# A change to a kernel

A Trainium2 kernel in raw Bass. Each change is traced through the code before it is run; then its result is given, and at the end why.

## The inputs

From the reference program:

~~~python
kernel_name = 'mk_gnn_resnorm_d4_gnn_r16_126f6d'
~~~

The reference program's inputs, by name, type and shape:

~~~text
x: float32 [6250, 128]
src: int32 [100000]
dst: int32 [100000]
L0_gnn_Wq: float32 [128, 128]
L0_gnn_Wk: float32 [128, 128]
L0_gnn_Wv: float32 [128, 128]
L0_gnn_Wo: float32 [128, 128]
L0_gnn_bo: float32 [128]
L0_gnn_W1: float32 [256, 128]
L0_gnn_b1: float32 [256]
L0_gnn_W2: float32 [128, 256]
L0_gnn_b2: float32 [128]
L0_gnn_bn1_w: float32 [128]
L0_gnn_bn1_b: float32 [128]
L0_gnn_bn2_w: float32 [128]
L0_gnn_bn2_b: float32 [128]
L1_gnn_Wq: float32 [128, 128]
L1_gnn_bq: float32 [128]
L1_gnn_Wk: float32 [128, 128]
L1_gnn_bk: float32 [128]
L1_gnn_Wv: float32 [128, 128]
L1_gnn_bv: float32 [128]
L1_gnn_Wskip: float32 [128, 128]
L1_gnn_bskip: float32 [128]
L1_gnn_Wbeta: float32 [384, 1]
L2_gnn_W1: float32 [128, 100]
L2_gnn_b1: float32 [100]
L2_gnn_W2: float32 [100, 100]
L2_gnn_b2: float32 [100]
L2_gnn_W3: float32 [100, 100]
L2_gnn_b3: float32 [100]
L2_gnn_W4: float32 [100, 128]
L2_gnn_b4: float32 [128]
L3_gnn_W1a: float32 [128, 256]
L3_gnn_b1a: float32 [256]
L3_gnn_W1b: float32 [256, 256]
L3_gnn_b1b: float32 [256]
L3_gnn_W2a: float32 [256, 256]
L3_gnn_b2a: float32 [256]
L3_gnn_W2b: float32 [256, 128]
L3_gnn_b2b: float32 [128]
~~~

## The kernel

This version passes the check below. Parts that the changes do not touch are left out, as marked.

~~~python
from contextlib import ExitStack
import concourse.bass as bass
from concourse import mybir
P = 128
NODES, EDGES, D = 6250, 100000, 128
BLOCKS = -(-NODES // P)
LAST = NODES - (BLOCKS - 1) * P
TILES = -(-EDGES // P)
GB = 7
GROUPS = BLOCKS // GB
GN = GB * P
HALF = 4
UNROLL = 2 * HALF
TURNS = -(-(TILES + BLOCKS - 1) // UNROLL)
# ... lines 15 to 21 left out
H1, C1 = 4, D // 4
HID = 100
A0 = D + H0 + 1
A1 = D + H1
# ... lines 26 to 32 left out
AX = mybir.AxisListType
ds = bass.ds
# ... lines 35 to 37 left out
WIDE = BLOCKS * WIN
# ... lines 39 to 53 left out
class Memory:
    def __init__(self, nc, ctx):
        def sb(name, n, dt=F32):
            return ctx.enter_context(nc.sbuf_tensor(name, [P, n], dt))
# ... lines 58 to 61 left out
        arena = sb("arena", ARENA)
        self.used = 0
# ... lines 64 to 70 left out
        self.sums = big
        self.gin_sums = big[:, BLOCKS * A0:]
        self.q = big[:, BLOCKS * A0:]
        self.score = big[:, 0:SC]
# ... lines 75 to 77 left out
        self.weight = big[:, 9000:9000 + SC]
        self.x_scratch = split(self.q[:, 5000:5000 + ROWS * (P + 1)], ROWS, P + 1)
        self.feat = take(BLOCKS * P)
        rows = take(UNROLL * 2 * D)
        self.rows = split(rows, UNROLL, 2 * D)
        self.hit = split(take(UNROLL * P), 2, HALF, P)
        self.hitT = split(take(UNROLL * P), 2, HALF, P)
        self.prod = take(HALF * D)
        self.msg = split(take(2 * HALF * A0), 2, HALF, A0)
# ... lines 87 to 92 left out
        self.src = take(COLS, I32)
        self.idx = take(UNROLL, I32)
        self.block = take(COLS, I32)
# ... lines 96 to 98 left out
        self.ring4 = split(take(4 * HALF * 2 * D), 4 * HALF, 2 * D)
        self.idx4 = take(4 * HALF, I32)
        self.hit4 = split(take(4 * HALF * P), 4, HALF, P)
        self.used = 0
# ... lines 103 to 122 left out
        self.used = 0
# ... lines 124 to 135 left out
        self.w, at = {}, 0
# ... lines 137 to 140 left out
        self.column, at = {}, 0
# ... lines 142 to 145 left out
        self.spread, at = {}, 0
# ... lines 147 to 161 left out
        self.gathered = [ctx.enter_context(nc.semaphore(f"gathered{k}")) for k in range(UNROLL)]
        self.gathered_before = 0
        self.stored_before = 0
        self.gathered4 = [ctx.enter_context(nc.semaphore(f"gathered4_{r}")) for r in range(4)]
        self.gathered4_before = 0
        self.pool_stored = [ctx.enter_context(nc.semaphore("pool_stored"))]
        self.ps = ctx.enter_context(nc.psum_tensor("ps", [P, 8 * 512], F32))
    def bank(self, k, n=512):
        return self.ps[:, 512 * k:512 * k + n]
class Where:
    def __init__(self, block, flag):
        self.block, self.flag = block, flag
# ... lines 174 to 199 left out
            def _(sp):
                for s in sems:
                    sp.sem_clear(s)
        self.block = self.ctx.enter_context(nc.Block())
# ... lines 204 to 208 left out
def copies(ap, axis, n):
    ap = ap.unsqueeze(axis)
    shape = list(ap.shape)
    shape[axis] = n
    return ap.broadcast_to(shape)
def group_rows(table, g):
    return table[ds(g * GN, GN), :].rearrange("(b p) f -> p b f", p=P)
def load_blocks(engine, regs, m, first):
    engine.load(regs, m.block[0:1, ds(first, HALF)])
    return [engine.snap(r, min_val=0, max_val=BLOCKS - 1) for r in regs]
def wait(engine, sem, n):
    if not (isinstance(n, int) and n <= 0):
        engine.wait_ge(sem, n)
def registers(nc, engine, name, n=HALF):
    return [engine.alloc_register(f"{name}{k}") for k in range(n)]
def plan(nc, m, t, again=False):
    with Phase(nc, "plan2" if again else "plan", "rows_in params_in made conv ranked compared counted stepped based "
# ... lines 226 to 258 left out
        def _(pool):
            pool.iota(ints[:, 0:COLS], [[1, COLS]], base=0, channel_multiplier=0).then_inc(made, 1)
            pool.iota(ints[:, COLS:COLS + ROWS], [[P, ROWS]], base=0, channel_multiplier=1).then_inc(made, 1)
            pool.memset(m.ones[:, :], 1.0).then_inc(made, 1)
        @block.vector
        def _(dve):
# ... lines 265 to 289 left out
            for j in range(ROWS):
                c = slice(j * P, (j + 1) * P)
                dve.tensor_scalar(m.pick0[:, c], tile_of[:, c], m.tile_id[:, j:j + 1], None, ALU.is_equal).then_inc(picked, 1)
                before = max(j - 1, 0)
# ... lines 294 to 296 left out
            dve.tensor_scalar(block_of, block_of, -float(P), None, ALU.mult).then_inc(based, 1)
            dve.tensor_tensor(m.rows.rearrange("p a b -> p (a b)")[:, 0:COLS], ramp, tile_of, ALU.subtract).then_inc(based, 1)
# ... lines 299 to 302 left out
            for j in range(ROWS):
                c = slice(j * P, (j + 1) * P)
                dve.tensor_tensor(m.local[:, c], m.ps[:, 1024 + j * P:1024 + (j + 1) * P], block_of[:, c], ALU.add).then_inc(done, 1)
                dve.tensor_copy(m.src[:, c], m.ps[:, 2048 + j * P:2048 + (j + 1) * P]).then_inc(done, 1)
        @block.tensor
        def _(pe):
# ... lines 309 to 314 left out
            for j in range(ROWS):
                pe.wait_ge(picked, 2 * (j + 1))
                c = slice(j * P, (j + 1) * P)
                for at, rows in ((1024, m.dst_rows[:, :]), (2048, src_f)):
                    out = m.ps[:, at + j * P:at + (j + 1) * P]
                    mm = pe.matmul(out, rows[:, c], m.pick0[:, c], start=True, stop=(j == 0))
                    if j:
                        mm = pe.matmul(out, rows[:, (j - 1) * P:j * P], m.pick1[:, c], start=False, stop=True)
                    mm.then_inc(drawn, 1)
def gathers(pool, m, table, f, idx_copied, issued, free, gathered):
    with pool.Fori(0, TURNS) as i:
        for h in range(2):
            pool.wait_ge(free, 2 * i + h + 1)
            pool.tensor_copy(m.idx[:, h * HALF:(h + 1) * HALF],
                             m.src[:, ds(i * UNROLL + h * HALF, HALF)]).then_inc(idx_copied, 1)
            pool.wait_ge(idx_copied, 2 * i + h + 1)
            pool.sem_inc(issued, 1)
            for k in range(h * HALF, (h + 1) * HALF):
                pool.indirect_dma_start(m.rows[:, k, 0:f], None, table,
                                        bass.IndirectOffsetOnAxis(m.idx[:, k:k + 1], 0)).then_inc(gathered[k], 16)
def gathers4(pool, m, table, f, idx_copied, issued, free, gathered):
# ... lines 336 to 348 stand in the diff
def hits(dve, m, h, first):
    return dve.tensor_tensor(m.hit[:, h], copies(m.number[:, :], 1, HALF),
                             copies(m.local[:, ds(first, HALF)], 2, P), ALU.is_equal)
def sum_rows(nc, m, tag, table, f, sums, width):
    with Phase(nc, tag, "idx_copied issued free used added hit_ready", m.gathered) as (
            block, idx_copied, issued, free, used, added, hit_ready, *gathered):
        before = m.gathered_before
        m.gathered_before += 16 * TURNS
        @block.gpsimd
        def _(pool):
            gathers(pool, m, table, f, idx_copied, issued, free, gathered)
        @block.tensor
        def _(pe):
            pe.sem_inc(free, 2)
            with pe.Fori(0, TURNS) as i:
                for h in range(2):
                    pe.wait_ge(hit_ready, 2 * i + h + 1)
                    for k in range(HALF):
                        slot = h * HALF + k
                        pe.wait_ge(gathered[slot], before + 16 * i + 16)
                        pe.wait_ge(added, i * UNROLL + slot + 1)
                        pe.matmul(m.bank(slot, f), m.hit[:, h, k, :], m.rows[:, slot, 0:f],
                                  start=True, stop=True).then_inc(used, 1)
                    pe.wait_ge(used, i * UNROLL + (h + 1) * HALF)
                    pe.sem_inc(free, 1)
        @block.vector
        def _(dve):
            regs = registers(nc, dve, tag)
            dve.sem_inc(added, UNROLL)
            with dve.Fori(0, TURNS) as i:
                for h in range(2):
                    hits(dve, m, h, i * UNROLL + h * HALF).then_inc(hit_ready, 1)
                for h in range(2):
                    at = load_blocks(dve, regs, m, i * UNROLL + h * HALF)
                    for k in range(HALF):
                        slot = h * HALF + k
                        to = sums[:, ds(at[k] * width, f)]
                        dve.wait_ge(used, i * UNROLL + slot + 1)
                        dve.wait_ge(added, UNROLL + i * UNROLL + slot)
                        dve.tensor_tensor(to, to, m.bank(slot, f), ALU.add).then_inc(added, 1)
def attend(nc, m, table):
    with Phase(nc, "at0", "idx_copied issued free used added hit_ready turned copied q_ready multiplied "
# ... lines 391 to 393 left out
        before = m.gathered4_before
# ... lines 395 to 397 left out
        def _(pool):
            gathers4(pool, m, table, 2 * D, idx_copied, issued, free, gathered)
        @block.tensor
        def _(pe):
            regs = registers(nc, pe, "at0pe")
            pe.sem_inc(free, 4)
            def products(j, r):
# ... lines 405 to 409 left out
                pe.wait_ge(used, (j + 2) * HALF)
                pe.sem_inc(free, 1)
            def turn(j, r):
                pe.wait_ge(hit_ready, j + 1)
                wait(pe, copied, j - 1)
# ... lines 415 to 417 left out
            def queries(j, h):
                at = load_blocks(pe, regs, m, j * HALF)
                pe.wait_ge(copied, j + 1)
                wait(pe, multiplied, j - 1)
                for k in range(HALF):
                    mm = pe.matmul(m.bank(6 + h)[:, k * P:(k + 1) * P], m.hitT[:, h, k, :],
                                   m.q[:, ds(at[k] * D, D)], start=True, stop=True)
                mm.then_inc(q_ready, 1)
            def half(j, r):
                turn(j + 2, (r + 2) % 4)
                products(j, r)
                queries(j + 2, r % 2)
            pe.sem_inc(used, HALF)
            turn(0, 0)
            turn(1, 1)
            queries(0, 0)
            queries(1, 1)
            for j in range(4):
                half(j, j)
            with pe.Fori(1, TURNS // 2) as i:
                for r in range(4):
                    half(4 * i + r, r)
        @block.scalar
        def _(act):
            def copy(j, h):
                act.wait_ge(turned, j + 1)
                wait(act, q_ready, j - 1)
                act.activation(m.hitT[:, h], m.bank(4 + h).rearrange("p (k n) -> p k n", k=HALF), ACT.Copy).then_inc(copied, 1)
            def exps(j, h):
                act.wait_ge(clipped, j + 1)
# ... lines 448 to 462 stand in the diff
            dve.memset(m.msg[:, :, :, D + H0:A0], 1.0).then_inc(ones_in, 1)
            dve.wait_ge(ones_in, 1)
            dve.sem_inc(added, HALF)
            def half(i, j, h, r, first=False):
                if not first:
                    at = load_blocks(dve, regs, m, (j - 1) * HALF)
                def add(k):
                    if first:
                        return
                    to = m.sums[:, ds(at[k] * A0, A0)]
                    dve.wait_ge(used, j * HALF + k + 1)
                    dve.wait_ge(added, j * HALF + k)
                    dve.tensor_tensor(to, to, m.bank(k, A0), ALU.add).then_inc(added, 1)
                rows = m.ring4[:, r * HALF:(r + 1) * HALF, :]
                dve.wait_ge(q_ready, j + 1)
                dve.wait_ge(gathered[r], before + 64 * i + 64)
                prod = m.prod[:, :].rearrange("p (k n) -> p k n", k=HALF)
                dve.tensor_tensor(prod, rows[:, :, 0:D],
                                  m.bank(6 + h).rearrange("p (k n) -> p k n", k=HALF), ALU.mult).then_inc(multiplied, 1)
                add(0)
                dve.wait_ge(multiplied, j + 1)
                dve.tensor_reduce(raw[:, h], m.prod[:, :].rearrange("p (n c) -> p n c", c=C0), AX.X, ALU.add).then_inc(reduced, 1)
                add(1)
                dve.wait_ge(reduced, j + 1)
# ... lines 487 to 489 left out
                wait(dve, used, j * HALF)
                hits4(dve, m, (r + 2) % 4, (j + 2) * HALF).then_inc(hit_ready, 1)
                add(3)
                dve.wait_ge(weights_ready, j + 1)
                dve.tensor_tensor(m.msg[:, h, :, 0:D].rearrange("p k (n c) -> p k n c", c=C0),
                                  rows[:, :, D:2 * D].rearrange("p k (n c) -> p k n c", c=C0),
                                  copies(m.msg[:, h, :, D:D + H0], 3, C0), ALU.mult).then_inc(weighted, 1)
            hits4(dve, m, 0, 0).then_inc(hit_ready, 1)
            hits4(dve, m, 1, HALF).then_inc(hit_ready, 1)
            half(0, 0, 0, 0, True)
            for j in range(1, 4):
                half(0, j, j % 2, j)
            with dve.Fori(1, TURNS // 2) as i:
                for r in range(4):
                    half(i, 4 * i + r, r % 2, r)
            at = load_blocks(dve, regs, m, (2 * TURNS - 1) * HALF)
            for k in range(HALF):
                to = m.sums[:, ds(at[k] * A0, A0)]
# ... lines 508 to 602 stand in the diff
            with act.Fori(0, TURNS) as i:
                for h in range(2):
                    act.wait_ge(added, i * UNROLL + (h + 1) * HALF)
                    act.activation(m.msg[:, h, :, D:A1],
                                   m.weight[:, ds((i * UNROLL + h * HALF) * H1, HALF * H1)].rearrange("p (k n) -> p k n", n=H1),
                                   ACT.Copy).then_inc(weights_ready, 1)
        @block.vector
# ... lines 610 to 641 stand in the diff
        turned_scores = m.stage_c[:, 0:H1 * P]
        turned_picks = m.stage_a[:, 0:2 * P]
        @block.tensor
        def _(pe):
            for j in range(ROWS):
                c = slice(j * P, (j + 1) * P)
                if j:
                    pe.wait_ge(copied, 2 * j)
                for h in range(H1):
# ... lines 651 to 653 left out
                pe.wait_ge(copied, 2 * (j + 1))
# ... lines 655 to 662 left out
        def _(act):
            for j in range(ROWS):
                act.wait_ge(turned, j + 1)
                if j:
                    act.wait_ge(placed, 2 * j - 1)
                act.activation(turned_scores, m.bank(0), ACT.Copy).then_inc(copied, 1)
                act.activation(turned_picks, m.bank(1, 2 * P), ACT.Copy).then_inc(copied, 1)
        @block.vector
        def _(dve):
            for j in range(ROWS):
                dve.wait_ge(placed, min(2 * (j + 2) - 1, 2 * ROWS - 1))
                dve.tensor_copy(m.srow[:, j], m.bank(2 + j % 2).rearrange("p (h e) -> p h e", h=H1)).then_inc(taken, 1)
# ... lines 675 to 752 left out
        def _(act):
            for j in range(ROWS):
                act.wait_ge(maxed, ROWS + j + 1)
                act.activation(m.srow[:, j], m.srow[:, j], ACT.Exp, scale=float(C1) ** -0.5).then_inc(exped, 1)
# ... lines 757 to 782 left out
def turn_blocks(pe, m, bank, of, rows=P):
# ... lines 784 to 813 left out
def project0(nc, m, t, table):
    with Phase(nc, "pr0", "loaded projected dve_out act_out stage_free zeroed", m.pool_stored) as (
            block, loaded, projected, dve_out, act_out, stage_free, zeroed, stored):
        before = m.stored_before
# ... lines 818 to 820 left out
        def _(sp):
            with sp.Fori(0, GROUPS) as g:
                sp.wait_ge(projected, g * GB + GB)
                sp.dma_start(m.stage_a[:, :], t["xT"][:, ds(g * GN, GN)]).then_inc(loaded, 16)
        @block.tensor
        def _(pe):
            pe.sem_inc(projected, GB)
            with pe.Fori(0, GROUPS) as g:
                pe.wait_ge(loaded, g * 16 + 16)
                for b in range(GB):
                    pe.wait_ge((dve_out, act_out)[b % 2], g * share[b % 2] + b // 2 + 1)
                    pe.matmul(m.bank(b, 3 * D), m.stage_a[:, b * P:(b + 1) * P], m.w["wqkv0"][:, 0, :],
                              start=True, stop=True).then_inc(projected, 1)
# ... lines 834 to 845 left out
        def _(act):
            act.sem_inc(act_out, share[1])
            with act.Fori(0, GROUPS) as g:
                act.wait_ge(stage_free, g + 1)
                for b in range(1, GB, 2):
                    act.wait_ge(projected, g * GB + GB + b + 1)
                    act.activation(m.q[:, ds((g * GB + b) * D, D)], m.bank(b)[:, 0:D], ACT.Copy)
                    act.activation(m.stage_c[:, b * 2 * D:(b + 1) * 2 * D], m.bank(b)[:, D:3 * D], ACT.Copy).then_inc(act_out, 1)
        @block.gpsimd
        def _(pool):
            pool.sem_inc(stage_free, 1)
            with pool.Fori(0, GROUPS) as g:
                pool.wait_ge(dve_out, (g + 2) * share[0])
                pool.wait_ge(act_out, (g + 2) * share[1])
                pool.dma_start(group_rows(table, g), blocks(m.stage_c[:, :], 2 * D)).then_inc(stored, 16)
                pool.wait_ge(stored, before + g * 16 + 16)
                pool.sem_inc(stage_free, 1)
# ... lines 863 to 880 left out
def attend_out(nc, m, t):
    with Phase(nc, "ao0", "loaded inv scaled_in turned copied out done degs rooted2 stats rooted scaled") as (
# ... lines 883 to 886 left out
        def _(sp):
            with sp.Fori(0, GROUPS) as g:
                sp.wait_ge(done, g + 1)
                sp.dma_start(m.stage_c[:, 0:GN], t["xT"][:, ds(g * GN, GN)]).then_inc(loaded, 16)
# ... lines 891 to 912 left out
        def _(pe):
            with pe.Fori(0, GROUPS) as g:
                pe.wait_ge(scaled_in, g + 1)
                turn_blocks(pe, m, 0, m.stage_a).then_inc(turned, 1)
                pe.wait_ge(copied, g + 1)
                feature_product(pe, m, 2, [(m.w["wo"][:, 0, :], m.stage_b)]).then_inc(out, 1)
        @block.scalar
        def _(act):
            with act.Fori(0, GROUPS) as g:
                act.wait_ge(turned, g + 1)
                act.activation(m.stage_b[:, :], m.ps[:, 0:GN], ACT.Copy).then_inc(copied, 1)
            act.wait_ge(degs, 1)
            act.activation(m.norm[:, :], deg, ACT.Sqrt).then_inc(rooted2, 1)
            batch_root(act, m, stats, rooted)
def feed_forward(nc, m):
    with Phase(nc, "ff0", "normed hidden relu0 relu1 out done stats rooted scaled") as (
# ... lines 929 to 931 left out
        def _(act):
            act.sem_inc(done, 1)
            with act.Fori(0, GROUPS) as g:
                act.wait_ge(done, g + 1)
                act.activation(m.stage_a[:, :], m.feat[:, ds(g * GN, GN)], ACT.Identity,
                               bias=m.shift, scale=m.scale).then_inc(normed, 1)
                act.wait_ge(hidden, g * 2 + 1)
                act.activation(act0, m.ps[:, 0:GN], ACT.Relu, bias=m.column["b1"][:, 0:1]).then_inc(relu0, 1)
            batch_root(act, m, stats, rooted)
        @block.tensor
        def _(pe):
            with pe.Fori(0, GROUPS) as g:
                pe.wait_ge(normed, g + 1)
                for o in range(2):
                    feature_product(pe, m, 2 * o, [(m.w["w1"][:, 0, o * P:(o + 1) * P], m.stage_a)]).then_inc(hidden, 1)
                pe.wait_ge(relu0, g + 1)
                pe.wait_ge(relu1, g + 1)
                feature_product(pe, m, 4, [(m.w["w2"][:, 0, :], act0), (m.w["w2"][:, 1, :], act1)]).then_inc(out, 1)
        @block.vector
        def _(dve):
            with dve.Fori(0, GROUPS) as g:
                dve.wait_ge(hidden, g * 2 + 2)
                dve.tensor_scalar(act1, m.ps[:, 1024:1024 + GN], m.column["b1"][:, 1:2], 0.0, ALU.add, ALU.max).then_inc(relu1, 1)
                dve.wait_ge(out, g + 1)
                dve.scalar_tensor_tensor(m.feat[:, ds(g * GN, GN)], m.ps[:, 2048:2048 + GN], m.column["b2"],
# ... lines 957 to 969 stand in the diff
            act.sem_inc(done, 1)
            with act.Fori(0, GROUPS) as g:
                act.wait_ge(done, g + 1)
                act.activation(m.stage_a[:, :], m.feat[:, ds(g * GN, GN)], ACT.Identity,
                               bias=m.shift, scale=m.scale).then_inc(normed, 1)
                take_roots(act, m, root, stats, rooted, g)
                act.wait_ge(lned, g * GB + GB)
                act.activation(m.x[:, ds(g * GN, GN)], m.stage_b[:, :], ACT.Copy).then_inc(xed, 1)
                act.wait_ge(turned2, g + 1)
                act.activation(m.stage_a[:, :], m.ps[:, 1024:1024 + GN], ACT.Copy).then_inc(copied2, 1)
# ... lines 980 to 982 left out
                act.sem_inc(done, 1)
        @block.tensor
        def _(pe):
            pe.sem_inc(evened, 4)
# ... lines 987 to 998 left out
        def _(dve):
            with dve.Fori(0, GROUPS) as g:
                dve.wait_ge(turned, g + 1)
                dve.tensor_tensor(m.stage_b[:, :], m.ps[:, 0:GN], m.x[:, ds(g * GN, GN)], ALU.add).then_inc(added, 1)
                dve.wait_ge(added, g + 1)
# ... lines 1004 to 1008 left out
                    at = (g * GB + b) * D
                    dve.tensor_tensor(m.q[:, ds(at, D)], ps[:, 0:D], bias[:, 0:D], ALU.add).then_inc(evac, 1)
                    dve.tensor_tensor(m.stage_c[:, b * 2 * D:(b + 1) * 2 * D], ps[:, D:3 * D], bias[:, D:3 * D],
                                      ALU.add).then_inc(evac, 1)
                    dve.tensor_tensor(m.feat[:, ds(at, D)], ps[:, 3 * D:4 * D], bias[:, 3 * D:4 * D], ALU.add).then_inc(evac, 1)
        @block.gpsimd
        def _(pool):
# ... lines 1016 to 1024 stand in the diff
            block, vec, gate, stats, summing, rooted, inverted, lned, turned, copied, xed, projected, placed, stored, done):
        root = m.small[:, 330:330 + GB]
        z = blocks(m.small[:, 200:200 + GB * H1], H1)
        logit, beta = m.small[:, 340:340 + GB], m.small[:, 350:350 + GB]
        wbeta = m.spread["wbeta"]
        steps = 11
        @block.vector
        def _(dve):
            dve.tensor_tensor(m.prod[:, 0:D], wbeta[:, 0:D], wbeta[:, 2 * D:3 * D], ALU.add).then_inc(vec, 1)
            dve.tensor_tensor(m.prod[:, D:2 * D], wbeta[:, D:2 * D], wbeta[:, 2 * D:3 * D], ALU.subtract).then_inc(vec, 1)
            dve.sem_inc(done, 1)
            with dve.Fori(0, GROUPS) as g:
                s = blocks(m.sums[:, ds(g * (GB * A1), GB * A1)], A1)
# ... lines 1038 to 1042 left out
                dve.tensor_scalar(z, s[:, :, D:A1], 1e-16, None, ALU.max).then_inc(vec, 1)
# ... lines 1044 to 1046 left out
                dve.tensor_tensor(blocks(a).rearrange("p b (n c) -> p b n c", c=C1),
                                  s[:, :, 0:D].rearrange("p b (n c) -> p b n c", c=C1), copies(z, 3, C1), ALU.mult).then_inc(vec, 1)
                dve.tensor_tensor(blocks(b), blocks(skip), copies(m.prod[:, D:2 * D], 1, GB), ALU.mult).then_inc(vec, 1)
                after(4)
                dve.tensor_tensor(blocks(c), blocks(a), copies(m.prod[:, 0:D], 1, GB), ALU.mult).then_inc(vec, 1)
# ... lines 1052 to 1054 left out
                dve.tensor_reduce(logit, blocks(b), AX.X, ALU.add).then_inc(vec, 1)
# ... lines 1056 to 1059 left out
                dve.tensor_tensor(blocks(c), blocks(c), copies(beta, 2, P), ALU.mult).then_inc(vec, 1)
# ... lines 1061 to 1088 left out
def plan_windows(nc, m, t, x_table):
    with Phase(nc, "pw", "rows_in made vec compared counted picked drawn kept") as (
# ... lines 1091 to 1100 left out
        def _(sp):
            for to, name in ((dst_i, "dst"), (src_i, "src")):
                sp.dma_start(to.rearrange("p (j e) -> p j e", e=P),
                             t[name].rearrange("(j p) e -> p j e", p=P)).then_inc(rows_in, 16)
            sp.dma_start(x_table.rearrange("(b p) f -> p b f", p=P), blocks(m.x[:, :])).then_inc(kept, 16)
            sp.wait_ge(rows_in, 32)
            sp.wait_ge(kept, 16)
        @block.gpsimd
        def _(pool):
            pool.iota(m.wint, [[1, WCOLS]], base=0, channel_multiplier=0).then_inc(made, 1)
            pool.memset(m.zeros, 0.0).then_inc(made, 1)
            pool.memset(m.slots, 0.0).then_inc(made, 1)
# ... lines 1113 to 1181 left out
        def _(pe):
# ... lines 1183 to 1187 left out
            for j in range(ROWS):
                pe.wait_ge(picked, j + 1)
                for k in range(8):
                    rows = (dst_f, src_f)[k // 4]
# ... lines 1192 to 1197 left out
def count_edges(nc, m, adj):
    with Phase(nc, "ce", "hot product moved added cleaned stored0 stored1 stored2 stored3") as (
            block, hot, product, moved, added, cleaned, *stored):
        bank = lambda h, k: m.bank(h * HALF + k, WIDE)
        @block.vector
        def _(dve):
            regs = registers(nc, dve, "cedve", UNROLL)
# ... lines 1205 to 1208 left out
            def half(j, h, at, first=False):
                if not first or j:
                    dve.wait_ge(product, j * HALF)
                for k in range(HALF):
# ... lines 1213 to 1220 left out
                    to = m.slots[:, ds(at[k], WIDE)]
# ... lines 1222 to 1246 left out
        def _(act):
            regs = registers(nc, act, "ceact", 4 * HALF)
            def half(j, h, at=None, whole=None, seen=None):
# ... lines 1250 to 1272 left out
        def _(sp):
            regs = [sp.alloc_register(f"cesp{k}") for k in range(3 * HALF)]
            def half(j, r, first=False):
# ... lines 1276 to 1278 left out
                for k in range(HALF):
                    slot, to_block, to_part = (sp.snap(v, min_val=0, max_val=most) for v, most in
# ... lines 1281 to 1297 left out
def first_parts(nc, m, table):
    with Phase(nc, "fp", "rows_in vec") as (block, rows_in, vec):
        rows = blocks(m.parts[1].bitcast(F32)[:, 0:BLOCKS * HID], HID)
        parts = m.parts[0][:, 0:BLOCKS * 3 * HID].rearrange("p (b t f) -> p b t f", t=3, f=HID)
        @block.sync
        def _(sp):
            sp.dma_start(rows, table.rearrange("(b p) f -> p b f", p=P)).then_inc(rows_in, 16)
            sp.wait_ge(rows_in, 16)
# ... lines 1306 to 1315 left out
def dense(nc, m, tag, adj, kind, f, source, fn=None, target=None, weights=(), biases=(), check=False, out=None):
# ... lines 1317 to 1324 left out
    with Phase(nc, tag, "loaded0 loaded1 loaded2 multiplied checked summed scaled turned copied hidden relued projected vec "
# ... lines 1326 to 1339 left out
        def _(sp):
            def load(b, k, i):
                wait(sp, multiplied, b - 2)
                if check:
                    wait(sp, checked, b - 2)
                rows = adj[b * P:(b + 1) * P, :] if isinstance(b, int) else adj[ds(b * P, P), :]
                sp.dma_start(m.adj[k], rows).then_inc(loaded[k], 16)
                if kind == "gin_end":
                    store(b - 3)
# ... lines 1349 to 1425 left out
        def _(dve):
            def finish(b, k, i):
# ... lines 1428 to 1450 left out
                if kind == "gcn":
                    dve.wait_ge(projected, b + 1)
                    then(dve.tensor_scalar(m.h[:, 0:fn], out_bank[:, 0:fn], here, None, ALU.mult))
                    rows = m.h[:, 0:fn]
# ... lines 1455 to 1458 left out
                if gin:
                    dve.wait_ge(projected, b + 1)
                    then(dve.tensor_tensor(m.h[:, 0:fn], out_bank[:, 0:fn], biases[1], ALU.add))
                    rows = m.h[:, 0:fn]
# ... lines 1463 to 1466 left out
                if end:
# ... lines 1468 to 1478 left out
                    rows = x
                if target is not None:
                    fo = D if end else fn
                    ho = -(-fo // D)
                    to = m.parts[target][:, ds(b * (3 * fo), 3 * fo)].rearrange("p (h t f) -> p h t f", h=ho, t=3)
# ... lines 1484 to 1498 left out
    def _(sp):
        with sp.Fori(0, GROUPS) as g:
            sp.wait_ge(placed, g + 1)
            if xed is not None:
                sp.wait_ge(xed, g + 1)
            sp.sem_inc(done, 1)
            sp.dma_start(group_rows(table, g), blocks(m.sums[:, ds(g * GN, GN)])[:, :, 0:f]).then_inc(stored, 16)
        sp.wait_ge(stored, 16 * GROUPS)
# ... lines 1507 to 1532 left out
        def _(act):
            with act.Fori(0, GROUPS) as g:
                act.wait_ge(turned, g + 1)
                act.activation(m.stage_b[0:HID, :], m.ps[0:HID, 0:GN], ACT.Relu, bias=bias[0:HID, :]).then_inc(relued, 1)
# ... lines 1537 to 1560 left out
        def _(act):
            with act.Fori(0, GROUPS) as g:
                take_roots(act, m, root, stats, rooted, g)
                act.wait_ge(lned, g * GB + GB)
                act.activation(m.x[:, ds(g * GN, GN)], m.stage_b[:, :], ACT.Copy).then_inc(xed, 1)
        @block.sync
        def _(sp):
            with sp.Fori(0, GROUPS) as g:
                sp.wait_ge(placed, g + 1)
                sp.wait_ge(xed, g + 1)
                sp.sem_inc(done, 1)
                sp.dma_start(group_rows(table, g), blocks(m.gin_sums[:, ds(g * GN, GN)])).then_inc(stored, 16)
            sp.wait_ge(stored, 16 * GROUPS)
# ... lines 1574 to 1616 left out
        def _(sp):
            with sp.Fori(0, GROUPS) as g:
                sp.wait_ge(placed, g + 1)
                sp.sem_inc(done, 1)
                sp.dma_start(group_rows(table, g), blocks(m.sums[:, ds(g * 2 * GN, 2 * GN)], 2 * D)).then_inc(stored, 16)
            sp.wait_ge(stored, 16 * GROUPS)
def gin_bank(m, b, n):
    return m.bank(6 + b % 2, n)
def gin_end(nc, m, out):
    with Phase(nc, "gf3", "staged turned copied0 copied1 hidden relu0 relu1 projected vec stats summing rooted inverted lned stored done") as (
# ... lines 1627 to 1663 left out
        def _(dve):
            a, b = m.stage_a[:, :], m.stage_b[:, :]
            with dve.Fori(0, GROUPS) as g:
# ... lines 1667 to 1671 left out
                dve.tensor_tensor(blocks(a), blocks(m.ps[:, 0:GN]), copies(m.spread["b2b"], 1, GB), ALU.add).then_inc(vec, 1)
# ... lines 1673 to 1677 left out
        def _(sp):
            with sp.Fori(0, GROUPS - 1) as g:
                sp.wait_ge(lned, g * GB + GB)
                sp.dma_start(group_rows(out, g), blocks(m.stage_c[:, 0:GN])).then_inc(stored, 16)
                sp.wait_ge(stored, g * 16 + 16)
                sp.sem_inc(done, 1)
            sp.wait_ge(lned, GROUPS * GB)
            first = (GROUPS - 1) * GN
            whole = (GB - 1) * P
            sp.dma_start(out[first:first + whole, :].rearrange("(b p) f -> p b f", p=P),
                         blocks(m.stage_c[:, 0:whole])).then_inc(stored, 16)
            sp.dma_start(out[first + whole:NODES, :], m.stage_c[0:LAST, whole:whole + P]).then_inc(stored, 16)
            sp.wait_ge(stored, 16 * (GROUPS + 1))
def restore(nc, m, x, sums):
    with Phase(nc, "re", "loaded") as (block, loaded):
        @block.sync
        def _(sp):
            sp.dma_start(blocks(m.x[:, :]), x.rearrange("(b p) f -> p b f", p=P)).then_inc(loaded, 16)
            sp.dma_start(blocks(m.sums[:, 0:BLOCKS * P])[:, :, 0:HID],
                         sums.rearrange("(b p) f -> p b f", p=P)).then_inc(loaded, 16)
            sp.wait_ge(loaded, 32)
def clear_sums(nc, m, n):
    with Phase(nc, "cs", "zeroed") as (block, zeroed):
        @block.vector
        def _(dve):
# ... lines 1703 to 1709 stand in the diff
        plan(nc, m, t)
        project0(nc, m, t, tables["kv"])
# ... lines 1712 to 1723 stand in the diff
        first_parts(nc, m, tables["h1"])
        layer = lambda c, w: dict(fn=w.shape[2], weights=[w], biases=[c])
        dense(nc, m, "d1", adj, "gcn", HID, 0, target=1, **layer(m.column["c1"], m.w["g2"]))
        dense(nc, m, "d2", adj, "gcn", HID, 1, target=0, **layer(m.column["c2"], m.w["g3"]))
        dense(nc, m, "d3", adj, "gcn", HID, 0, target=1, **layer(m.column["c3"], m.w["g4"]))
        dense(nc, m, "d4", adj, "gcn_end", D, 1, target=0, biases=[m.spread["c4"]])
        dense(nc, m, "d5", adj, "gin", D, 0, fn=2 * D, target=1, weights=[m.w["w1a"], m.w["w1b"]],
              biases=[m.column["b1a"], m.spread["b1b"]])
        dense(nc, m, "d6", adj, "gin_end", 2 * D, 1, fn=D, weights=[m.w["w2a"], m.w["w2b"]],
              biases=[m.column["b2a"], m.spread["b2b"]], check=True, out=out)
        Phase.flag = m.flag
        plan(nc, m, t, again=True)
        restore(nc, m, tables["x1"], tables["h1"])
        sum_rows(nc, m, "s1", tables["h1"], HID, m.sums, D)
        gcn_step(nc, m, "n1", m.w["g2"], m.column["c1"], HID, tables["h2"])
        sum_rows(nc, m, "s2", tables["h2"], HID, m.sums, D)
        gcn_step(nc, m, "n2", m.w["g3"], m.column["c2"], HID, tables["h3"])
        sum_rows(nc, m, "s3", tables["h3"], HID, m.sums, D)
        gcn_step(nc, m, "n3", m.w["g4"], m.column["c3"], D, tables["h4"])
        sum_rows(nc, m, "s4", tables["h4"], D, m.sums, D)
        gcn_end(nc, m, tables["x"])
        sum_rows(nc, m, "s5", tables["x"], D, m.gin_sums, D)
        gin_step(nc, m, tables["g"])
        sum_rows(nc, m, "s6", tables["g"], 2 * D, m.sums, 2 * D)
        gin_end(nc, m, out)
        Phase.flag = None
# ... lines 1750 to 1785 left out
~~~

## The check

Each version is built for the chip and then run in the instruction-level simulator with its race detector on. The run must end, and the outputs must be finite and agree with the reference within bounds. A version can fail by a data race, a semaphore race, a deadlock, NaN or inf, wrong values, a read of memory that it has not written, or a refusal by the build. The simulator fills memory that was never written with NaN and refuses most reads of bytes that still belong to an earlier tile. The race detector takes semaphore waits and drains, with what follows from them, as order. Queue order serves between TensorE's matmuls and transposes, except in the row-tile case below; on another engine it does not order a compute instruction's write after an earlier compute instruction's read, whatever the distance. It also counts as data races, when nothing orders them, two engines on one PSUM bank and 32-partition quadrant, reads included; two matmuls from different row tiles of one tiling mode into one bank and quadrant; and two Pool instructions in which different Q7 cores both read or both write the same 16 partitions, the cores being counted from each operand's start partition. A wait on an engine's compute instruction covers its earlier compute instructions. Most reads of SBUF or PSUM bytes last written under another tensor's name are refused, padding included.

## Change 1, to the kernel above

~~~diff
--- before.py
+++ after.py
@@ -336,13 +336,14 @@
     with pool.Fori(0, TURNS // 2) as i:
         for r in range(4):
             pool.wait_ge(free, 4 * i + r + 1)
-            pool.tensor_copy(m.idx4[:, r * HALF:(r + 1) * HALF],
-                             m.src[:, ds(i * (4 * HALF) + r * HALF, HALF)]).then_inc(idx_copied, 1)
             pool.wait_ge(idx_copied, 4 * i + r + 1)
             pool.sem_inc(issued, 1)
             for k in range(HALF):
                 pool.indirect_dma_start(m.ring4[:, r * HALF + k, 0:f], None, table,
                                         bass.IndirectOffsetOnAxis(m.idx4[:, r * HALF + k:r * HALF + k + 1], 0)).then_inc(gathered[r], 16)
+def copy_indices(act, m, j, r, issued, idx_copied):
+    wait(act, issued, j - 2)
+    act.activation(m.idx4[:, r * HALF:(r + 1) * HALF], m.src[:, ds(j * HALF, HALF)], ACT.Copy).then_inc(idx_copied, 1)
 def hits4(dve, m, r, first):
     return dve.tensor_tensor(m.hit4[:, r], copies(m.number[:, :], 1, HALF),
                              copies(m.local[:, ds(first, HALF)], 2, P), ALU.is_equal)
@@ -448,15 +449,20 @@
                 wait(act, used, j * HALF)
                 act.activation(m.msg[:, h, :, D:D + H0], raw[:, h].rearrange("p (k n) -> p k n", k=HALF),
                                ACT.Exp, scale=float(C0) ** -0.5).then_inc(weights_ready, 1)
+            copy_indices(act, m, 0, 0, issued, idx_copied)
+            copy_indices(act, m, 1, 1, issued, idx_copied)
+            copy_indices(act, m, 2, 2, issued, idx_copied)
             copy(0, 0)
             copy(1, 1)
-            for j in range(2):
-                exps(j, j)
-                copy(j + 2, j)
-            with act.Fori(1, TURNS) as i:
-                for h in range(2):
-                    exps(2 * i + h, h)
-                    copy(2 * i + h + 2, h)
+            for j in range(4):
+                exps(j, j % 2)
+                copy(j + 2, j % 2)
+                copy_indices(act, m, j + 3, (j + 3) % 4, issued, idx_copied)
+            with act.Fori(1, TURNS // 2) as i:
+                for r in range(4):
+                    exps(4 * i + r, r % 2)
+                    copy(4 * i + r + 2, r % 2)
+                    copy_indices(act, m, 4 * i + r + 3, (r + 3) % 4, issued, idx_copied)
         @block.vector
         def _(dve):
             regs = registers(nc, dve, "at0dve")
@@ -508,95 +514,128 @@
                 dve.wait_ge(used, 2 * TURNS * HALF + k + 1)
                 dve.wait_ge(added, 2 * TURNS * HALF + k)
                 dve.tensor_tensor(to, to, m.bank(k, A0), ALU.add).then_inc(added, 1)
-def score(nc, m, table):
-    with Phase(nc, "sc1", "idx_copied issued free hit_ready turned copied q_ready multiplied reduced", m.gathered) as (
-            block, idx_copied, issued, free, hit_ready, turned, copied, q_ready, multiplied, reduced, *gathered):
-        before = m.gathered_before
-        m.gathered_before += 16 * TURNS
+def score(nc, m, table, edge_values):
+    with Phase(nc, "sc1", "idx_copied issued free hit_ready turned copied q_ready multiplied reduced "
+               "kept0 kept1 kept2 kept3", m.gathered4) as (
+            block, idx_copied, issued, free, hit_ready, turned, copied, q_ready, multiplied, reduced,
+            kept0, kept1, kept2, kept3, *gathered):
+        before = m.gathered4_before
+        m.gathered4_before += 64 * (TURNS // 2)
+        kept = (kept0, kept1, kept2, kept3)
         @block.gpsimd
         def _(pool):
-            gathers(pool, m, table, D, idx_copied, issued, free, gathered)
+            gathers4(pool, m, table, 2 * D, idx_copied, issued, free, gathered)
+        @block.sync
+        def _(sp):
+            def keep(j, r, i):
+                sp.wait_ge(gathered[r], before + 64 * i + 64)
+                sp.dma_start(edge_values[ds(j * P, P), :].rearrange("p (k f) -> p k f", k=HALF),
+                             m.ring4[:, r * HALF:(r + 1) * HALF, D:2 * D]).then_inc(kept[r], 16)
+                if not (isinstance(j, int) and j == 0):
+                    sp.wait_ge(kept[r - 1], 16 * i + (16 if r else 0))
+                    sp.wait_ge(multiplied, j)
+                    sp.sem_inc(free, 1)
+            sp.sem_inc(free, 4)
+            for r in range(4):
+                keep(r, r, 0)
+            with sp.Fori(1, TURNS // 2) as i:
+                for r in range(4):
+                    keep(4 * i + r, r, i)
+            sp.wait_ge(kept[3], 16 * (TURNS // 2))
         @block.tensor
         def _(pe):
             regs = registers(nc, pe, "sc1pe")
-            pe.sem_inc(free, 2)
-            def queries(j, h, first=False):
+            def queries(j, h):
                 pe.wait_ge(hit_ready, j + 1)
-                if not first:
-                    pe.wait_ge(copied, j - 1)
+                wait(pe, copied, j - 1)
                 for k in range(HALF):
                     mm = pe.transpose(m.bank(4 + h)[:, k * P:(k + 1) * P], m.hit[:, h, k, :], m.ident[:, :])
                 mm.then_inc(turned, 1)
                 at = load_blocks(pe, regs, m, j * HALF)
                 pe.wait_ge(copied, j + 1)
-                if not first:
-                    pe.wait_ge(multiplied, j - 1)
+                wait(pe, multiplied, j - 1)
                 for k in range(HALF):
                     mm = pe.matmul(m.bank(6 + h)[:, k * P:(k + 1) * P], m.hitT[:, h, k, :],
                                    m.q[:, ds(at[k] * D, D)], start=True, stop=True)
                 mm.then_inc(q_ready, 1)
-            queries(0, 0, True)
-            queries(1, 1, True)
+            queries(0, 0)
+            queries(1, 1)
             with pe.Fori(1, TURNS) as i:
                 queries(2 * i, 0)
                 queries(2 * i + 1, 1)
         @block.scalar
         def _(act):
-            def copy(j, h, first=False):
+            def half(j, r):
                 act.wait_ge(turned, j + 1)
-                if not first:
-                    act.wait_ge(q_ready, j - 1)
-                act.activation(m.hitT[:, h], m.bank(4 + h).rearrange("p (k n) -> p k n", k=HALF), ACT.Copy).then_inc(copied, 1)
-            copy(0, 0, True)
-            copy(1, 1, True)
-            with act.Fori(1, TURNS) as i:
-                copy(2 * i, 0)
-                copy(2 * i + 1, 1)
+                wait(act, q_ready, j - 1)
+                act.activation(m.hitT[:, r % 2], m.bank(4 + r % 2).rearrange("p (k n) -> p k n", k=HALF), ACT.Copy).then_inc(copied, 1)
+                copy_indices(act, m, j + 3, (r + 3) % 4, issued, idx_copied)
+            for j in range(3):
+                copy_indices(act, m, j, j, issued, idx_copied)
+            for j in range(4):
+                half(j, j)
+            with act.Fori(1, TURNS // 2) as i:
+                for r in range(4):
+                    half(4 * i + r, r)
         @block.vector
         def _(dve):
             prod = m.prod[:, :].rearrange("p (k n) -> p k n", k=HALF)
-            def scores(i, j, h):
+            def half(i, j, r):
+                dve.wait_ge(turned, j)
+                hits(dve, m, (r + 1) % 2, (j + 1) * HALF).then_inc(hit_ready, 1)
                 dve.wait_ge(q_ready, j + 1)
-                for k in range(HALF):
-                    dve.wait_ge(gathered[h * HALF + k], before + 16 * i + 16)
-                dve.tensor_tensor(prod, m.rows[:, h * HALF:(h + 1) * HALF, 0:D],
-                                  m.bank(6 + h).rearrange("p (k n) -> p k n", k=HALF), ALU.mult).then_inc(multiplied, 1)
+                dve.wait_ge(gathered[r], before + 64 * i + 64)
+                if not (isinstance(j, int) and j == 0):
+                    dve.wait_ge(reduced, j)
+                dve.tensor_tensor(prod, m.ring4[:, r * HALF:(r + 1) * HALF, 0:D],
+                                  m.bank(6 + r % 2).rearrange("p (k n) -> p k n", k=HALF), ALU.mult).then_inc(multiplied, 1)
                 dve.wait_ge(multiplied, j + 1)
-                dve.sem_inc(free, 1)
                 dve.tensor_reduce(m.score[:, ds(j * HALF * H1, HALF * H1)],
                                   m.prod[:, :].rearrange("p (n c) -> p n c", c=C1), AX.X, ALU.add).then_inc(reduced, 1)
-                dve.wait_ge(reduced, j + 1)
-            def next_hits(j, h):
-                dve.wait_ge(turned, j)
-                hits(dve, m, h, j * HALF).then_inc(hit_ready, 1)
             hits(dve, m, 0, 0).then_inc(hit_ready, 1)
-            with dve.Fori(0, TURNS) as i:
-                next_hits(2 * i + 1, 1)
-                scores(i, 2 * i, 0)
-                next_hits(2 * i + 2, 0)
-                scores(i, 2 * i + 1, 1)
+            hits(dve, m, 1, HALF).then_inc(hit_ready, 1)
+            first = True
+            for r in range(4):
+                if r:
+                    half(0, r, r)
+                else:
+                    dve.wait_ge(q_ready, 1)
+                    dve.wait_ge(gathered[0], before + 64)
+                    dve.tensor_tensor(prod, m.ring4[:, 0:HALF, 0:D],
+                                      m.bank(6).rearrange("p (k n) -> p k n", k=HALF), ALU.mult).then_inc(multiplied, 1)
+                    dve.wait_ge(multiplied, 1)
+                    dve.tensor_reduce(m.score[:, 0:HALF * H1],
+                                      m.prod[:, :].rearrange("p (n c) -> p n c", c=C1), AX.X, ALU.add).then_inc(reduced, 1)
+            with dve.Fori(1, TURNS // 2) as i:
+                for r in range(4):
+                    half(i, 4 * i + r, r)
             dve.memset(m.score[:, STEPS * H1:SC], 0.0).then_inc(reduced, 1)
-def sum_values(nc, m, table):
-    with Phase(nc, "va1", "idx_copied issued free used added hit_ready weights_ready weighted", m.gathered) as (
-            block, idx_copied, issued, free, used, added, hit_ready, weights_ready, weighted, *gathered):
-        before = m.gathered_before
-        m.gathered_before += 16 * TURNS
-        @block.gpsimd
-        def _(pool):
-            gathers(pool, m, table, D, idx_copied, issued, free, gathered)
+def sum_values(nc, m, edge_values):
+    with Phase(nc, "va1", "used added hit_ready weights_ready weighted read0 read1 read2 read3") as (
+            block, used, added, hit_ready, weights_ready, weighted, read0, read1, read2, read3):
+        read = (read0, read1, read2, read3)
+        @block.sync
+        def _(sp):
+            def load(j, r):
+                wait(sp, weighted, j - 3)
+                sp.dma_start(m.ring4[:, r * HALF:(r + 1) * HALF, 0:D],
+                             edge_values[ds(j * P, P), :].rearrange("p (k f) -> p k f", k=HALF)).then_inc(read[r], 16)
+            for r in range(4):
+                load(r, r)
+            with sp.Fori(1, TURNS // 2) as i:
+                for r in range(4):
+                    load(4 * i + r, r)
         @block.tensor
         def _(pe):
-            pe.sem_inc(free, 2)
             with pe.Fori(0, TURNS) as i:
                 for h in range(2):
                     j = 2 * i + h
                     pe.wait_ge(hit_ready, j + 1)
                     pe.wait_ge(weighted, j + 1)
                     pe.wait_ge(weights_ready, j + 1)
+                    pe.wait_ge(added, j * HALF + HALF)
                     for k in range(HALF):
-                        slot = h * HALF + k
-                        pe.wait_ge(added, i * UNROLL + slot + 1)
-                        pe.matmul(m.bank(slot, A1), m.hit[:, h, k, :], m.msg[:, h, k, 0:A1],
+                        pe.matmul(m.bank(h * HALF + k, A1), m.hit[:, h, k, :], m.msg[:, h, k, 0:A1],
                                   start=True, stop=True).then_inc(used, 1)
         @block.scalar
         def _(act):
@@ -610,32 +649,38 @@
         def _(dve):
             regs = registers(nc, dve, "va1")
             dve.sem_inc(added, UNROLL)
-            def weigh(i, j, h):
-                hits(dve, m, h, j * HALF).then_inc(hit_ready, 1)
+            def half(i, j, r):
+                h = r % 2
+                first = isinstance(j, int) and j < 2
+                if not first:
+                    at = load_blocks(dve, regs, m, (j - 2) * HALF)
                 for k in range(HALF):
-                    dve.wait_ge(gathered[h * HALF + k], before + 16 * i + 16)
-                dve.tensor_tensor(m.msg[:, h, :, 0:D].rearrange("p k (n c) -> p k n c", c=C1),
-                                  m.rows[:, h * HALF:(h + 1) * HALF, 0:D].rearrange("p k (n c) -> p k n c", c=C1),
-                                  copies(m.weight[:, ds(j * HALF * H1, HALF * H1)].rearrange("p (k n) -> p k n", n=H1), 3, C1),
-                                  ALU.mult).then_inc(weighted, 1)
-                dve.wait_ge(weighted, j + 1)
-                dve.sem_inc(free, 1)
-            def adds(j, h):
+                    if not first:
+                        to = m.sums[:, ds(at[k] * A1, A1)]
+                        if k == 0:
+                            dve.wait_ge(used, (j - 1) * HALF)
+                        dve.wait_ge(added, j * HALF + k)
+                        dve.tensor_tensor(to, to, m.bank(h * HALF + k, A1), ALU.add).then_inc(added, 1)
+                    if k == 1:
+                        hits(dve, m, h, j * HALF).then_inc(hit_ready, 1)
+                    if k == 2:
+                        dve.wait_ge(read[r], 16 * i + 16)
+                        dve.tensor_tensor(m.msg[:, h, :, 0:D].rearrange("p k (n c) -> p k n c", c=C1),
+                                          m.ring4[:, r * HALF:(r + 1) * HALF, 0:D].rearrange("p k (n c) -> p k n c", c=C1),
+                                          copies(m.weight[:, ds(j * HALF * H1, HALF * H1)].rearrange("p (k n) -> p k n", n=H1), 3, C1),
+                                          ALU.mult).then_inc(weighted, 1)
+            for j in range(4):
+                half(0, j, j)
+            with dve.Fori(1, TURNS // 2) as i:
+                for r in range(4):
+                    half(i, 4 * i + r, r)
+            for j in (2 * TURNS - 2, 2 * TURNS - 1):
                 at = load_blocks(dve, regs, m, j * HALF)
                 for k in range(HALF):
                     to = m.sums[:, ds(at[k] * A1, A1)]
                     dve.wait_ge(used, j * HALF + k + 1)
                     dve.wait_ge(added, UNROLL + j * HALF + k)
-                    dve.tensor_tensor(to, to, m.bank(h * HALF + k, A1), ALU.add).then_inc(added, 1)
-            weigh(0, 0, 0)
-            weigh(0, 1, 1)
-            adds(0, 0)
-            with dve.Fori(1, TURNS) as i:
-                weigh(i, 2 * i, 0)
-                adds(2 * i - 1, 1)
-                weigh(i, 2 * i + 1, 1)
-                adds(2 * i, 0)
-            adds(2 * TURNS - 1, 1)
+                    dve.tensor_tensor(to, to, m.bank(j % 2 * HALF + k, A1), ALU.add).then_inc(added, 1)
 def softmax_rows(nc, m):
     with Phase(nc, "sr1", "turned copied placed taken") as (block, turned, copied, placed, taken):
         by_step = m.score.rearrange("p (s h) -> p h s", h=H1)
@@ -957,13 +1002,13 @@
                                          m.stage_a[:, :], ALU.add, ALU.add).then_inc(done, 1)
             dve.wait_ge(done, GROUPS + 1)
             batch_stats(dve, m, stats, m.column["n2w"], m.column["n2b"], rooted, scaled)
-def project1(nc, m, t, keys, values):
+def project1(nc, m, t, table):
     with Phase(nc, "pr1", "normed turned added stats summing rooted inverted lned turned2 copied2 xed projected "
                "evened evac stage_free done kept", m.pool_stored) as (
             block, normed, turned, added, stats, summing, rooted, inverted, lned, turned2, copied2, xed, projected,
             evened, evac, stage_free, done, kept, stored):
         before = m.stored_before
-        m.stored_before += 32 * GROUPS
+        m.stored_before += 16 * GROUPS
         root = m.small[:, 330:330 + GB]
         @block.scalar
         def _(act):
@@ -1016,9 +1061,8 @@
             kv = blocks(m.stage_c[:, :], 2 * D)
             with pool.Fori(0, GROUPS) as g:
                 pool.wait_ge(evac, g * 3 * GB + 3 * GB)
-                pool.dma_start(group_rows(keys, g), kv[:, :, 0:D]).then_inc(stored, 16)
-                pool.dma_start(group_rows(values, g), kv[:, :, D:2 * D]).then_inc(stored, 16)
-                pool.wait_ge(stored, before + g * 32 + 32)
+                pool.dma_start(group_rows(table, g), kv).then_inc(stored, 16)
+                pool.wait_ge(stored, before + g * 16 + 16)
                 pool.sem_inc(stage_free, 1)
 def skip_gate(nc, m, table):
     with Phase(nc, "sg1", "vec gate stats summing rooted inverted lned turned copied xed projected placed stored done") as (
@@ -1703,7 +1747,8 @@
             dve.memset(m.sums[:, 0:n], 0.0).then_inc(zeroed, 1)
 def program(nc, t, out):
     tables = {n: nc.dram_tensor(f"table_{n}", (BLOCKS * P, f), F32, kind="Internal").ap() for n, f in
-              (("kv", 2 * D), ("k", D), ("v", D), ("h1", HID), ("h2", HID), ("h3", HID), ("h4", D), ("x", D), ("g", 2 * D), ("x1", D))}
+              (("kv", 2 * D), ("kv1", 2 * D), ("h1", HID), ("h2", HID), ("h3", HID), ("h4", D), ("x", D), ("g", 2 * D), ("x1", D))}
+    edge_values = nc.dram_tensor("edge_values", (2 * TURNS * P, HALF * D), F32, kind="Internal").ap()
     adj = nc.dram_tensor("adjacency", (ADJ_BLOCKS * P, SLOTS * WIDE), BF16, kind="Internal").ap()
     with ExitStack() as ctx:
         m = Memory(nc, ctx)
@@ -1712,12 +1757,12 @@
         attend(nc, m, tables["kv"])
         attend_out(nc, m, t)
         feed_forward(nc, m)
-        project1(nc, m, t, tables["k"], tables["v"])
-        score(nc, m, tables["k"])
+        project1(nc, m, t, tables["kv1"])
+        score(nc, m, tables["kv1"], edge_values)
         softmax_rows(nc, m)
         softmax_weights(nc, m)
         clear_sums(nc, m, BLOCKS * A1)
-        sum_values(nc, m, tables["v"])
+        sum_values(nc, m, edge_values)
         skip_gate(nc, m, tables["h1"])
         plan_windows(nc, m, t, tables["x1"])
         count_edges(nc, m, adj)
~~~

### Trace

1. Hunks in order.
- gathers4: the Pool copy into `m.idx4` goes. `copy_indices` writes it from ScalarE, with `issued` and `idx_copied`.
- attend, scalar: prologue of three index copies, then steps of four.
- score: `m.ring4`, `gathered4`, `kept0..3`, a sync-engine store to DRAM `edge_values`, a reshaped vector loop.
- sum_values: gathers replaced by sync loads into `m.ring4`; `read0..3`; vector loop `half`.
- project1: one store per group, `stored` by 16.
- program: tables `kv1` and `edge_values`, call arguments.

2. Sizes. TILES = 782 and BLOCKS = 49, so 830/8 rounds up to TURNS = 104. That gives 208 groups, and TURNS // 2 = 52 turns of four. Even, so no group is lost. `edge_values` has 2*104*128 rows of 512 floats; group 207 uses the last 128.

3. Index copy operand. ScalarE reads and writes int32 in SBUF with Copy. The engine computes in fp32, and row numbers below 6272 are exact. The last copy is j = 210, columns 840 to 843 of `m.src`. COLS is in a left-out line, but ROWS*P columns are written in plan, and the unchanged `hits4` already reads to column 839, so seven blocks of 128 (896) are implied.

4. attend counts. Copies 0, 1, 2 precede everything; after `exps(j)` and `copy(j + 2)` comes copy j+3, waiting `issued` >= j+1. Pool for group j waits `free` >= j+1, then `idx_copied` >= j+1, then increments `issued`. At j = 0, copy 3 needs group 0 begun; its indices came first. At j = 207, copy 210 needs `issued` 208, which is Pool's total. No cycle.

5. attend overwrite. Copy j+3 lands in the slot of group j-1. `exps(j)` first waits `clipped` >= j+1, which follows vector work that waited `gathered[r]` for group j and, earlier, j-1. The gather that read the old indices is complete.

6. score overwrite of idx4. Here `half(j)` waits `turned` >= j+1 and `q_ready` >= j-1, then copy j+3 waits `issued` >= j+1. Does this order the write after group j-1's index read? `turned` j+1 follows hits(j), issued by the vector engine after its gathered wait for j-2, one short. `free` >= j+1 covers only j-3. So the remaining order is Pool's: `pool.sem_inc(issued, 1)` for group j comes after the four `indirect_dma_start` of j-1. Descriptors are built on the Pool cores, so the indices are read while Pool handles those DMAs, before the transfer. The check states that a wait on an engine's compute instruction covers its earlier compute instructions, and that is the cover `issued` needs. The PSUM page of the Trainium skill warns that a sequencer-only increment fires on dispatch rather than completion. The order rests on the index read belonging to Pool's instruction; this stays the weak place.

7. score ring. `keep(j)` waits gathered, stores half D:2D, waits `kept` of j-1, `multiplied` >= j, then `free` becomes 4+j. Group j+4 needs `free` >= j+5, so keep(j+1): the store of j is done (kept[r-1], with 16*i at r = 0 naming slot 3 of the turn before) and multiply j is done. At j = 4, keep(4) waits kept[3] >= 16, which is store 3. The last wait, kept[3] >= 832, completes all stores. Both halves of each row are gathered with f = 2D, so no unwritten bytes are read.

8. score vector loop. hits 0 and 1 first; group 0 by hand; half(1) waits `turned` >= 1, rewrites hit[0] for group 2, read only by transposes. Prod is rewritten after `reduced` >= j, its earlier reader. Banks 6 and 7 are rewritten after `multiplied` >= j-1, and banks 4 and 5 after `copied` >= j-1. hitT is rewritten after `q_ready` >= j-1, group j-2's products. At j = 207 hits(208) reads columns 832 to 835, in range.

9. The removed `dve.wait_ge(reduced, j + 1)` leaves the closing memset from STEPS*H1 unordered after the last reduce, which writes columns 3312 to 3327. If STEPS were 830 the two would overlap at 3320. The STEPS line is left out. TURNS spells out TILES + BLOCKS - 1, which hints that STEPS is the padded 832; then they are disjoint. Not decided by printed lines.

10. sum_values ring. `load(j)` waits `weighted` >= j-3, the multiply of j-4, the slot's last reader. Vector waits `read[r]` >= 16*i+16, one DMA per step. Group 4 needs weighted 1 and read[0] 32; both fit. `edge_values` was fully written in score, whose sync program waited for it.

11. sum_values banks. `added` starts at 8; half(j) adds group j-2 with waits 4j+k, matching 8+4(j-2)+k. PE for j waits 4j+4, all adds of j-2. `used` >= (j-1)*4 is all matmuls of j-2, so rewriting hit[h] and msg is safe. ScalarE's weight copy waits the same 4j+4. No cycle: half(j) needs the matmuls of j-2, which need half(j-2), and load(j), which needs the multiply of j-4. Tail j = 206 waits `added` 832 = 8+4*206, and 207 waits 836; the bank halves agree.

12. project1. One store of [128, 7, 256] matches `group_rows(table, g)`; `before + g * 16 + 16` agrees with `stored_before += 16 * GROUPS`. Every row of `kv1` is written before score gathers.

13. Arena overlay. `m.hit` and `m.ring4` are now live together, and their takes are successive unless a left-out line resets the counter; the visible resets stand after `hit4`.

14. Weighing. Counts, ring reuse, DRAM order and banks all close. The riskiest new access is ScalarE's write of `m.idx4` in score, held by `wait(act, issued, j - 2)` through Pool's order alone; next is the memset at STEPS. Should either fail it would be as a data race. The forecast is a pass, with real doubt.

Verdict before the run: it passes the check (chance of passing: 60 in 100).

### Result

The version failed with a data race.

~~~text
RaceCondition: Single-core race (core 0)
WRITE(arena) without proper synchronization with prior op READ(arena) that updates gathered4_0 to 3344, but this WRITE only waited on gathered4_0 >= 3328.
Prior Instruction I-2806 :  PL DMACopy out=[dt.float32@arena_set+33993:[[40200, 128], [1, 256]]] in=[dt.float32@table_kv1_set:[[256, 6272], [1, 256]], dt.int32@arena_set+38089:[[40200, 128], [1, 1]], R[Pool_last_index_2804]] queue=qPoolDynamic mode=Copy oob_is_err=True cce_op=AluOpType.bypass single_packet=False ant_dge_precooked=False  update:S[gathered4_0]+=16
Current Instruction I-3210 : ACT Activation wait:S[sc1_issued]>=2 out=[dt.int32@arena_set+38089:[[40200, 128], [1, 4]]] in=[dt.int32@arena_set+29521:[[40200, 128], [1, 4]], 0, 1, 0] func=ActivationFunctionType.Copy  update:S[sc1_idx_copied]++1
~~~

## Trying a fix

Step 6 found it: I-3210, copy 4 waiting `sc1_issued` >= 2, overwrites slot 0 of `m.idx4` at 38089 with only 3328 known, while group 0's gather I-2806 reaches 3344. ScalarE needs `multiplied` >= j. Step 9's likely memset overlap also gets a `reduced` wait.

~~~diff
--- before.py
+++ after.py
@@ -570,4 +570,5 @@
                 wait(act, q_ready, j - 1)
                 act.activation(m.hitT[:, r % 2], m.bank(4 + r % 2).rearrange("p (k n) -> p k n", k=HALF), ACT.Copy).then_inc(copied, 1)
+                wait(act, multiplied, j)
                 copy_indices(act, m, j + 3, (r + 3) % 4, issued, idx_copied)
             for j in range(3):
@@ -610,4 +611,5 @@
                 for r in range(4):
                     half(i, 4 * i + r, r)
+            dve.wait_ge(reduced, 2 * TURNS)
             dve.memset(m.score[:, STEPS * H1:SC], 0.0).then_inc(reduced, 1)
 def sum_values(nc, m, edge_values):
~~~

Multiply j-1 follows the vector engine's wait for all 64 increments of group j-1, so `multiplied` >= j completes the index reads before copy j+3. That multiply needs hit copies through j-1 and indices copied steps earlier, all ahead of the new wait, so no cycle arises. The memset waits for 208 reductions, exactly the number issued. The remaining risk is a fault in `sum_values`, which the stopped run had not reached. Chance of passing: 85 in 100.

The patched version passed the check.

The pass confirms the `multiplied` wait as a cure in the simulator; the version was not run on a chip. It gives up overlap: ScalarE's index copy, and hit copies behind it, wait for multiply j-1. "Step 9's likely memset overlap" misreads that step, which left `STEPS` open and leaned to 832, disjoint. The memset wait guesses at a left-out line; no run tested it alone, and it may be unneeded order.

## Why change 1 failed

Here the gather's read of its indices stays open until the gather's own semaphore reports it, as the message's demand on that semaphore shows. In the earlier `score`, Pool's own `tensor_copy` followed `free`, which the vector engine raised after it had waited for the gathered data and multiplied it.

On a chip: the PSUM page says a sequencer-only increment marks dispatch, not completion, so the order is unproven and harm is unclear (not run).

The trace in hindsight. Step 6 found the exact place and counted correctly that `turned` and `free` fall short of group j-1; it named `q_ready` >= j-1, which falls short too, without counting it. It then closed on "the indices are read while Pool handles those DMAs, before the transfer", which no printed line establishes. It also stretched "a wait on an engine's compute instruction covers its earlier compute instructions" to DMAs. `pool.sem_inc(issued, 1)` follows the `indirect_dma_start` calls in issue order only; their completion is `.then_inc(gathered[r], 16)`. The PSUM warning that it cited pointed the other way. Running j = 1 by hand shows that ScalarE has no gather wait of this phase behind copy 4. Step 5 showed the contrast: in `attend` the copy follows `exps`, which sits behind vector work that waited on `gathered`.

The trace's second suspicion, the closing memset of step 9, stays undecided: the patched version puts a `reduced` wait in front of it, and no message named it.

To carry over. When the refill of an index buffer moves from the gathering engine to another, check that the new writer's waits reach the completion semaphore of the gathers that read the slot; a counter raised after issuing them does not.
